# A change to a kernel

A Trainium2 kernel in Tile for eight cores. Each change is traced through the code before it is run; then its result is given, and at the end why.

## The inputs

From the reference program:

~~~python
kernel_name = 'mk_early_fusion_d1_tok_img256_r4_aef951'
~~~

The reference program's inputs, by name, type and shape, before any split over the cores:

~~~text
x: bfloat16 [4, 64, 56, 56]
txt: bfloat16 [4, 77, 64]
L0_tok_W1: bfloat16 [576, 64]
L0_tok_b1: bfloat16 [64]
L0_tok_W2: bfloat16 [64, 576]
L0_tok_b2: bfloat16 [576]
L0_tok_W3: bfloat16 [576, 64]
L0_tok_b3: bfloat16 [64]
L0_attn_W_Q: bfloat16 [64, 64]
L0_attn_W_V: bfloat16 [64, 64]
L0_attn_W_O: bfloat16 [64, 64]
L0_ffn_gate_w: bfloat16 [64, 8]
L0_ffn_gate_b: bfloat16 [8]
L0_ffn_W1: bfloat16 [8, 64, 128]
L0_ffn_b1: bfloat16 [8, 128]
L0_ffn_W2: bfloat16 [8, 128, 64]
L0_ffn_b2: bfloat16 [8, 64]
~~~

## The kernel

This version passes the check below. Parts that the changes do not touch are left out, as marked.

~~~python
import math
import numpy as np
import concourse.bass as bass
from concourse import mybir
F32 = mybir.dt.float32
F16 = mybir.dt.float16
BF16 = mybir.dt.bfloat16
I32 = mybir.dt.int32
ACT = mybir.ActivationFunctionType
ALU = mybir.AluOpType
AX = mybir.AxisListType
ENG = mybir.EngineType
T = 3213
NI = 112
NT = 7
NP = NI + NT
NJ = 14
NC = NP * NJ
BOUNDS = [0, 401, 803, 1204, 1606, 2007, 2409, 2810, 3212, 3213]
W57 = 57
NS_SYNC = 7
C_CN, C_MK, C_MF, C_OH, C_EP, C_IN = 0, 140, 280, 392, 518, 532
C_O126 = 546
C_RSV = C_O126 + NP
C_RB = C_RSV + 126
C_B1 = C_RB + 126
C_BS = C_B1 + NJ
C_BB = C_BS + NJ
C_B2 = C_BB + NJ
C_HM = C_B2 + NJ
C_CT = C_HM + 2
C_END = C_CT + 140
H_TRIG, H_PM, H_IV = 0, 1792, 1792 + 126
H_TRI = H_IV + 19 * NJ
H_END = H_TRI + 128
def input_shard_spec():
    b = ("core_a", "core_b")
    return {"x": (b, None, None, None), "txt": (b, None, None)}
def _tokens(half):
    tok = np.full((NP, NJ), -1, np.int64)
    for p in range(NI):
        tok[p] = 1568 * half + 14 * p + np.arange(NJ)
    if half == 1:
        for p in range(NT):
            tok[NI + p, :11] = 3136 + 11 * p + np.arange(11)
    return tok
# ... lines 47 to 61 left out
    st = np.array(BOUNDS[:-1])
# ... lines 63 to 77 left out
        def put(c, a):
            a = a.reshape(a.shape[0], -1)
            f[: a.shape[0], c : c + a.shape[1]] = a
# ... lines 81 to 132 left out
def _ns_schedule():
    l, cs = 2e-9, []
    for it in range(17):
        if it < 16:
            le = max(l, 0.02)
            a = le + 1.0
            c = 4.0 / (a * a)
            l = min(c * l * (a - l), c * le)
        else:
            a, c = 2.0, 1.0
        cs.append((a, c))
    return cs
def kernel(tc, ins, outs):
# ... lines 146 to 150 left out
    with (
        tc.tile_pool(name="cst", bufs=1) as cst,
        tc.tile_pool(name="wk", bufs=1) as wk,
        tc.tile_pool(name="ch", bufs=2) as ch,
        tc.tile_pool(name="ps2", bufs=3, space=bass.MemoryType.PSUM) as ps2,
        tc.tile_pool(name="ps1", bufs=2, space=bass.MemoryType.PSUM) as ps1,
    ):
        def pbig(name):
            return ps2.tile([128, 2, 512], F32, name=name, tag="big")
        def pone(name, dt=F32):
            return ps1.tile([128, 512 if dt == F32 else 1024], dt, name=name, tag="one")
        V, G_, S_ = nc.vector, nc.gpsimd, nc.scalar
        mm = nc.tensor.matmul
        x = ins["x"]
        idf = cst.tile([128, 128], F32, name="idf")
        wq = cst.tile([64, 64], BF16, name="wq")
        sm_x = cst.tile([128, 28, 56], BF16, name="sm_x")
        hm = cst.tile([128, 2], F32, name="hm")
        halo = cst.tile([128, 1, 56], BF16, name="halo")
        w1s = cst.tile([128, 9, 64], BF16, name="w1s")
        w2 = cst.tile([64, 576], BF16, name="w2")
        w3s = cst.tile([128, 9, 64], BF16, name="w3s")
        b1 = cst.tile([64, 1], BF16, name="b1")
        b2r = cst.tile([128, 9], BF16, name="b2r")
        b3 = cst.tile([64, 1], BF16, name="b3")
        txt = cst.tile([77, 64], BF16, name="txt")
        wv = cst.tile([64, 64], BF16, name="wv")
        wo = cst.tile([64, 64], BF16, name="wo")
        ph = cst.tile([128, H_END], F16, name="ph")
        pf = cst.tile([128, C_END], F32, name="pf")
        fw1 = cst.tile([128, 8, 128], BF16, name="fw1")
        G_.memset(fw1[64:128], 0.0)
        fw2 = cst.tile([128, 8, 64], BF16, name="fw2")
        gw = cst.tile([65, 8], BF16, name="gw")
        fb2 = cst.tile([8, 64], BF16, name="fb2")
        b2v = ins["L0_tok_b2"][:].rearrange("(c k) -> c k", k=9)
        xs = x[0, :, bass.ds(half * 28, 28), :]
        xh = x[0, :, bass.ds(28 - half, 1), :]
        def load_pairs(eng, dst, src):
            s = src.rearrange("(c k) o -> c (k o)", k=9)
            eng.dma_start(out=dst[0:64].rearrange("p k o -> p (k o)"), in_=s)
            eng.dma_start(out=dst[64:128, 0:8].rearrange("p k o -> p (k o)"), in_=s[:, 64:576])
        def phl(t, nm):
            return dict(out=t[:], in_=tb[nm][bass.ds(half, 1), :, :].rearrange("a p c -> (a p) c"))
# ... lines 195 to 199 left out
        for hp in range(2):
# ... lines 201 to 219 left out
        NB = 1 + 31 * W57
        CH = 7 * W57
        warm = cst.tile([128, 512], BF16, name="warm")
        ones1 = cst.tile([1, 128], F32, name="ones1")
        dum = cst.tile([128, 4], F32, name="dum")
        dbuf = cst.tile([128, NB], BF16, name="dbuf")
        ebuf = cst.tile([128, NB], BF16, name="ebuf")
        idb = cst.tile([128, 128], BF16, name="idb")
        idh = cst.tile([128, 128], F16, name="idh")
        b1f = cst.tile([64, 1], F32, name="b1f")
        b2s = cst.tile([128, 9], F32, name="b2s")
        b3f = cst.tile([64, 1], F32, name="b3f")
        w2p = cst.tile([128, 9, 64], BF16, name="w2p")
        h1s = [cst.tile([128, 2, CH], F16, name=f"h1_{i}") for i in range(2)]
        wqf = cst.tile([64, 64], F32, name="wqf")
        cen = cst.tile([64, 64], F32, name="cen")
        cenh = cst.tile([64, 64], F16, name="cenh")
        i65 = cst.tile([64, 65], F16, name="i65")
        i65b = cst.tile([64, 65], BF16, name="i65b")
        qkw = cst.tile([64, 128], BF16, name="qkw")
        vw = cst.tile([64, 65], F16, name="vw")
        woT = cst.tile([64, 65], BF16, name="woT")
        mv = wk.tile([64, 65], F32, name="mv")
        eps = cst.tile([128, 1], F32, name="eps")
        blk = cst.tile([128, 2], BF16, name="blk")
        o64 = cst.tile([128, 2], BF16, name="o64")
        hT = cst.tile([64, NC + 2], F16, name="hT")
        hTj = hT[:, 0:NC].rearrange("p (j t) -> p j t", t=NP)
        rs_ = wk.tile([64, 1], F32, name="rs_")
        r1 = wk.tile([1, 2], F32, name="r1")
        alpha = wk.tile([64, 1], F32, name="alpha")
        nal = wk.tile([64, 1], F32, name="nal")
        cs = _ns_schedule()
        cas = [wk.tile([64, 1 if i <= NS_SYNC else 2, 64], F32, name=f"caI{i}") for i in range(17)]
        def rows(buf, p0, r0, n, s):
            a = 1 + r0 * W57 - s
            return buf[p0 : p0 + 64, a : a + n * W57].rearrange("p (r c) -> p r c", c=W57)[:, :, :56]
        def caI_src(i):
            return idf[0:64, 0:64].unsqueeze(1).to_broadcast([64, 1 if i <= NS_SYNC else 2, 64])
# ... lines 259 to 263 left out
        def pfc(c0, w):
            return pf[0:NP, c0 : c0 + NJ * w].rearrange("p (j g) -> p j g", g=w)
        def rsqrt_ops(xin, y, t):
            yi = y.bitcast(I32)
            yield V.tensor_scalar(out=yi, in0=xin.bitcast(I32), scalar1=1, scalar2=None, op0=ALU.logical_shift_right)
            yield V.tensor_scalar(out=yi, in0=yi, scalar1=-1, scalar2=0x5F3759DF, op0=ALU.mult, op1=ALU.add)
            for _ in range(2):
                yield V.tensor_tensor(out=t, in0=y, in1=y, op=ALU.mult)
                yield V.scalar_tensor_tensor(out=t, in0=t, scalar=-0.5, in1=xin, op0=ALU.mult, op1=ALU.mult)
                yield V.scalar_tensor_tensor(out=y, in0=t, scalar=1.5, in1=y, op0=ALU.add, op1=ALU.mult)
        HC = NC // 2
        qk = wk.tile([NP, NJ, 2, 64], BF16, name="qk")
        rt = wk.tile([NP, NJ, 2, 2, 64], BF16, name="rt")
        sqh = wk.tile([128, 834], BF16, name="sqh")
        sqq = wk.tile([128, 4, 417], BF16, name="sqq")
        st = wk.tile([NP, 3 * NJ], F32, name="st")
        rk = wk.tile([NP, 3 * NJ], F32, name="rk")
        rtmp = wk.tile([NP, 3 * NJ], F32, name="rtmp")
        nn = wk.tile([NP, 3 * NJ], F32, name="nn")
        n3 = wk.tile([NP, NJ, 2], F32, name="n3")
        rqk = wk.tile([NP, NJ, 2], F32, name="rqk")
        wi = wk.tile([NP, NJ, 2, 9], BF16, name="wi")
        v = wk.tile([NP, NJ, 65], F16, name="v")
        payload = wk.tile([19, 193], F32, name="payload")
        sgs = wk.tile([9, 2, 2, 64], F32, name="sgs")
        dq = wk.tile([NP, NJ, 64], F32, name="dq")
        dd = wk.tile([NP, NJ], F32, name="dd")
        A = wk.tile([NP, NJ, 10], F32, name="A")
        rsb = wk.tile([NP, 2, 65], F16, name="rsb")
        o16 = wk.tile([126, NP], F16, name="o16")
        rep8 = cst.tile([8, NJ, 8], BF16, name="rep8")
        b2sb = wk.tile([112, 64], F32, name="b2sb")
        b2bd = cst.tile([112, NJ, 64], F16, name="b2bd")
        x2T = wk.tile([128, NC], F16, name="x2T")
        D = wk.tile([NP, NJ, 9], F16, name="D")
        def token_qk(a):
            qq = pbig("qq")
            for k, (ja, n) in enumerate(((a * 7, 4), (a * 7 + 4, 3))):
                for jj in range(n):
                    mm(qq[0:NP, k, jj * 128 : jj * 128 + 128], lhsT=hTj[:, ja + jj, :], rhs=qkw[:], start=True, stop=True, skip_group_check=True)
                S_.copy(out=qk[:, ja : ja + n].rearrange("p j a c -> p (j a c)"), in_=qq[0:NP, k, 0 : n * 128])
            js = slice(a * 7, a * 7 + 7)
            G_.tensor_tensor(out=rt[:, js, :, 1, 32:64], in0=qk[:, js, :, 0:32], in1=tb4(a, 1, 32, 32), op=ALU.mult)
        def tb4(a, k, lo, n):
            return trig[:, k, a * 7 : a * 7 + 7, lo : lo + n].unsqueeze(2).to_broadcast([NP, 7, 2, n])
        def rt_ops(a):
            js = slice(a * 7, a * 7 + 7)
            yield V.tensor_tensor(out=rt[:, js, :, 0, :], in0=qk[:, js], in1=tb4(a, 0, 0, 64), op=ALU.mult)
            yield V.tensor_tensor(out=rt[:, js, :, 1, 0:32], in0=qk[:, js, :, 32:64], in1=tb4(a, 1, 0, 32), op=ALU.mult)
        def squares(a):
            qp = pbig("qp")
            for k in range(2):
                c0 = (2 * a + k) * 417
                mm(qp[:, k, 0:417], lhsT=qkw[:], rhs=hT[:, c0 : c0 + 417], start=True, stop=True)
            S_.activation(out=sqq[:, 2 * a : 2 * a + 2, :], in_=qp[:, :, 0:417], func=ACT.Square)
        def proj_h():
            hcp = pbig("hcp")
            for a in range(2):
                for k, c0 in enumerate((0, 417)):
                    mm(hcp[64 * a : 64 * a + 64, k, 0:417], lhsT=cenh[:], rhs=hT[:, a * HC + c0 : a * HC + c0 + 417], start=True, stop=True)
            S_.activation(out=sqh[:].rearrange("p (k c) -> p k c", k=2), in_=hcp[:, :, 0:417], func=ACT.Square)
        def proj_v():
            vp = pbig("vp")
            for j in range(NJ):
                mm(vp[0:NP, j // 7, (j % 7) * 65 : (j % 7) * 65 + 65], lhsT=hTj[:, j, :], rhs=vw[:], start=True, stop=True, skip_group_check=True)
            hpt["vp"] = vp
        with tc.manual_schedule(engines={ENG.PE, ENG.Activation, ENG.DVE, ENG.Pool}):
            V.memset(warm[:], 0.0)
            V.memset(ones1[:], 1.0)
            V.memset(dbuf[:, 0:1], 0.0)
# ... lines 334 to 338 left out
            def spin(n, w=256):
                for _ in range(n):
                    mm(wp[:, 0, 0:w], lhsT=warm[:, 0:128], rhs=warm[:, 0:w], start=True, stop=True)
# ... lines 342 to 359 left out
            X = wk.tile([64, 64], F32, name="X", tag="X", bufs=2)
            V.tensor_scalar(out=X[:], in0=tA[0:64, 0:64], scalar1=alpha[:], scalar2=None, op0=ALU.mult)
            N = wk.tile([64, 2, 64], F32, name="N", tag="N", bufs=2)
            V.tensor_scalar(out=nal[:], in0=alpha[:], scalar1=float(-c), scalar2=None, op0=ALU.mult)
            V.scalar_tensor_tensor(out=N[:, 0, :], in0=m0[0:64, 0:64], scalar=nal[:], in1=cas[0][:, 0, :], op0=ALU.mult, op1=ALU.add)
            V.tensor_copy(rows(ebuf, 0, 1, 28, 0), sm_x[0:64])
            V.tensor_copy(rows(dbuf, 64, 1, 28, 1), sm_x[64:128])
            V.tensor_copy(rows(ebuf, 64, 1, 28, 55), sm_x[64:128])
            for buf, p0, r, s, m in ((dbuf, 0, 0, 0, 0), (ebuf, 0, 0, 0, 0), (dbuf, 64, 0, 1, 0), (dbuf, 0, 29, 0, 1), (dbuf, 64, 29, 1, 1)):
                V.tensor_scalar(out=rows(buf, p0, r, 1, s), in0=halo[p0 : p0 + 64], scalar1=hm[p0 : p0 + 64, m : m + 1], scalar2=None, op0=ALU.mult)
            for i in range(1, 17):
                a, c = cs[i]
                S_.activation(out=cas[i][:], in_=caI_src(i), func=ACT.Copy, scale=float(c * a))
            G_.memset(w2p[64:128], 0.0)
            G_.memset(i65[:], 1.0 / 64)
            G_.memset(hTj[:, :, NI:NP], 0.0)
            G_.memset(hT[:, NC : NC + 2], 0.0)
            G_.memset(eps[:], 1e-5)
# ... lines 378 to 400 left out
            def ns_steps():
                nonlocal X, N
                for it in range(17):
                    a, c = cs[it]
                    NT_ = N[:, 0, :] if it <= NS_SYNC else N[:, 1, :]
                    last = it == 16
                    if not last:
                        a2, c2 = cs[it + 1]
                        caI = cas[it + 1]
                    w = 1 if it + 1 <= NS_SYNC else 2
                    Nn = None
                    if not last and it != NS_SYNC:
                        Tt = wk.tile([64, 2, 64], F32, name="Tt", bufs=2)
                        V.scalar_tensor_tensor(out=Tt[:, 0:w], in0=N[:, 0:w], scalar=float(-c2 * a), in1=caI[:, 0:w], op0=ALU.mult, op1=ALU.add)
                        n2 = pone("n2")
                        mm(n2[0:64, 0:64], lhsT=NT_, rhs=N[:, 0, :], start=True, stop=True)
                        if w == 2:
                            mm(n2[0:64, 64:128], lhsT=N[:, 0, :], rhs=NT_, start=True, stop=True)
                        Nn = wk.tile([64, 2, 64], F32, name="N", tag="N", bufs=2)
                        V.scalar_tensor_tensor(
                            out=Nn[:, 0:w].rearrange("p a c -> p (a c)"), in0=n2[0:64, 0 : 64 * w], scalar=float(c2 / c),
                            in1=Tt[:, 0:w].rearrange("p a c -> p (a c)"), op0=ALU.mult, op1=ALU.add,
                        )
                    xp_ = pone("xp_")
                    if last:
                        mm(xp_[0:64, 0:64], lhsT=X[:], rhs=NT_, start=True, stop=True)
                    else:
                        mm(xp_[0:64, 0:64], lhsT=NT_, rhs=X[:], start=True, stop=True)
                    if it == NS_SYNC:
                        mm(xp_[0:64, 64:128], lhsT=X[:], rhs=NT_, start=True, stop=True)
                        XX = wk.tile([64, 2, 64], F32, name="XX")
                        V.tensor_copy(XX[:].rearrange("p a c -> p (a c)"), xp_[0:64, 0:128])
                        yield
                        X = XX[:, 0, :]
                        n2 = pone("n2")
                        mm(n2[0:64, 0:64], lhsT=XX[:, 1, :], rhs=wqf[:], start=True, stop=True)
                        mm(n2[0:64, 64:128], lhsT=wqf[:], rhs=XX[:, 1, :], start=True, stop=True)
                        Nn = wk.tile([64, 2, 64], F32, name="N", tag="N", bufs=2)
                        V.scalar_tensor_tensor(out=Nn[:].rearrange("p a c -> p (a c)"), in0=n2[0:64, 0:128], scalar=float(-c2), in1=caI[:].rearrange("p a c -> p (a c)"), op0=ALU.mult, op1=ALU.add)
                    else:
                        X = wk.tile([64, 64], F32, name="X", tag="X", bufs=2)
                        V.tensor_copy(X[:], xp_[0:64, 0:64])
                    N = Nn
                    yield
                pk = pone("pk")
                mm(pk[0:64, 0:64], lhsT=cen[:], rhs=X[:], start=True, stop=True)
                S_.copy(out=qkw[:, 64:128], in_=pk[0:64, 0:64])
                yield
            h1t, hpt, tst, spt = {}, {}, {}, {}
            def h1_mm(pr, lo, hi):
                if lo == 0:
                    h1t[pr] = [pbig("h1p"), None]
                h1p = h1t[pr][0]
                for q in range(lo, hi):
                    cc, m = q // 5, q % 5
                    buf, off, K, tap = pairs[m]
                    o = off + pr * 2 * CH + cc * CH
                    mm(h1p[0:64, cc, 0:CH], lhsT=w1s[0:K, tap, :], rhs=buf[0:K, o : o + CH], start=(m == 0), stop=(m == 4))
                if hi == 10:
                    h1 = h1s[pr]
                    S_.activation(out=h1[0:64], in_=h1p[0:64, :, 0:CH], func=ACT.Relu, bias=b1f[:])
                    h1t[pr][1] = h1
            def sp_mm(u):
                pr, m = u // 5, u % 5
                K, tap = pairs[m][2:]
                sp = pbig("sp")
                for cc in range(2):
                    mm(sp[0:K, cc, 0:CH], lhsT=w2p[:, tap : tap + K // 64, :].rearrange("p k c -> p (k c)"), rhs=h1t[pr][1][:, cc, :], start=True, stop=True)
                s = ch.tile([128, 2 * CH], F16, name="s", bufs=3)
                S_.activation(out=s[0:K].rearrange("p (a c) -> p a c", a=2), in_=sp[0:K, :, 0:CH], func=ACT.Sigmoid, bias=b2s[0:K, tap : tap + 1])
                spt[u] = s
            def ts_mul(u):
                pr, m = u // 5, u % 5
                buf, off, K, tap = pairs[m]
                n0 = off + pr * 2 * CH
                ts = ch.tile([128, 2 * CH], F16, name="ts", bufs=3)
                V.tensor_tensor(out=ts[0:K], in0=spt[u][0:K], in1=buf[0:K, n0 : n0 + 2 * CH], op=ALU.mult)
                tst[u] = ts
            def w3_mm(u):
                pr, m = u // 5, u % 5
                K, tap = pairs[m][2:]
                if m == 0:
                    hpt[pr] = pbig("hp")
                hp = hpt[pr]
                for cc in range(2):
                    mm(hp[0:64, cc, 0:CH], lhsT=w3s[0:K, tap, :], rhs=tst[u][0:K, cc * CH : (cc + 1) * CH], start=(m == 0), stop=(m == 4))
            def h_out(pr):
                for cc in range(2):
                    q = (pr * 2 + cc) * 28
                    o_ = hTj[:, :, q : q + 28].rearrange("p j (r u) -> p r u j", u=4)
                    i_ = hpt[pr][0:64, cc, 0:CH].rearrange("p (r c) -> p r c", c=W57)[:, :, :56].rearrange("p r (u j) -> p r u j", j=NJ)
                    if cc == 0 or pr == 0:
                        S_.activation(out=o_, in_=i_, func=ACT.Identity, bias=b3f[:])
                    else:
                        V.tensor_scalar(out=o_, in0=i_, scalar1=b3f[:], scalar2=None, op0=ALU.add)
            def prep1():
                prep = pbig("prep")
                mm(prep[0:64, 0, 0:65], lhsT=wo[:], rhs=i65b[:], start=True, stop=True)
                mm(prep[0:64, 1, 128:205], lhsT=txt[:], rhs=idb[0:77, 0:77], start=True, stop=True, skip_group_check=True)
                mm(prep[0:64, 1, 0:64], lhsT=cen[:], rhs=wqf[:], start=True, stop=True, skip_group_check=True)
                S_.copy(out=woT[:], in_=prep[0:64, 0, 0:65])
                S_.copy(out=qkw[:, 0:64], in_=prep[0:64, 1, 0:64])
                S_.activation(
                    out=hTj[:, 0:11, NI:NP],
                    in_=prep[0:64, 1, 128:205].rearrange("p (t j) -> p j t", j=11),
                    func=ACT.Copy, scale=hm[0:64, 0:1],
                )
                hpt["prep"] = prep
            def prep2():
                prep = hpt["prep"]
                mm(prep[0:64, 0, 128:193], lhsT=wv[:], rhs=woT[:], start=True, stop=True, skip_group_check=True)
                S_.copy(out=mv[:], in_=prep[0:64, 0, 128:193])
            def prep3():
                prep = hpt["prep"]
                mm(prep[0:64, 0, 256:321], lhsT=cen[:], rhs=mv[:], start=True, stop=True, skip_group_check=True)
                S_.copy(out=vw[:], in_=prep[0:64, 0, 256:321])
            def tok_steps():
                spin(10)
                yield
                spin(6)
                h1_mm(0, 0, 5)
                yield
                h1_mm(0, 5, 10)
                prep1()
                yield
                sp_mm(0)
                h1_mm(1, 0, 3)
                prep2()
                yield
                sp_mm(1)
                h1_mm(1, 3, 6)
                prep3()
                yield
                ts_mul(0)
                h1_mm(1, 6, 10)
                yield
                for u in range(10):
                    if u + 1 < 10:
                        ts_mul(u + 1)
                    if u + 2 < 10:
                        sp_mm(u + 2)
                    w3_mm(u)
                    if u % 5 == 4:
                        h_out(u // 5)
                    yield
                proj_h()
                yield
                proj_v()
                yield
            g1, g2 = ns_steps(), tok_steps()
            live = [g1, g2]
            while live:
                for g in list(live):
                    try:
                        next(g)
                    except StopIteration:
                        live.remove(g)
            squares(0)
            squares(1)
            stp = pone("stp")
            for jj in range(7):
                mm(stp[0:NP, 2 * NJ + jj : 3 * NJ : 7], lhsT=sqh[:, jj * NP : jj * NP + NP], rhs=o64[:], start=True, stop=True, skip_group_check=True)
            token_qk(0)
            sqf = sqq[:].rearrange("p a c -> p (a c)")
            for j in range(NJ):
                mm(stp[0:NP, 2 * j : 2 * j + 2], lhsT=sqf[:, j * NP : j * NP + NP], rhs=blk[:], start=True, stop=True, skip_group_check=True)
            token_qk(1)
            S_.activation(out=dum[0:NP, 1:2], in_=qk[:, 13, 1, 0:1], func=ACT.Exp, scale=0.0)
            V.tensor_scalar(out=st[:, 2 * NJ :], in0=stp[0:NP, 2 * NJ : 3 * NJ], scalar1=1e-5, scalar2=None, op0=ALU.add)
            V.tensor_scalar(out=st[:, 0 : 2 * NJ], in0=stp[0:NP, 0 : 2 * NJ], scalar1=1e-30, scalar2=None, op0=ALU.max)
            chain = rsqrt_ops(st[:], rk[:], rtmp[:])
            fill = [f for a in range(2) for f in (rt_ops(a),)]
            for step, _ in enumerate(chain):
                if step % 2 == 1:
                    g = fill[0] if step < 4 else fill[1]
                    next(g, None)
            for g in fill:
                for _ in g:
                    pass
            V.tensor_tensor(out=nn[:], in0=st[:], in1=rk[:], op=ALU.mult)
            V.scalar_tensor_tensor(
                out=n3[:], in0=nn[:, 2 * NJ :].unsqueeze(2).to_broadcast([NP, NJ, 2]), scalar=1e-8,
                in1=nn[:, 0 : 2 * NJ].rearrange("p (j a) -> p j a", a=2), op0=ALU.mult, op1=ALU.add,
            )
            V.reciprocal(rqk[:], n3[:])
            V.tensor_tensor(
                out=wi[:], in0=opm.unsqueeze(2).to_broadcast([NP, NJ, 2, 9]),
                in1=rqk[:].unsqueeze(3).to_broadcast([NP, NJ, 2, 9]), op=ALU.mult,
            )
            vp = hpt["vp"]
            V.tensor_tensor(
                out=v[:].rearrange("p (a j) c -> p a j c", a=2), in0=vp[0:NP, :, 0:455].rearrange("p a (j c) -> p a j c", c=65),
                in1=rk[:, 2 * NJ :].unsqueeze(2).to_broadcast([NP, NJ, 65]).rearrange("p (a j) c -> p a j c", a=2), op=ALU.mult,
            )
            G_.tensor_tensor(out=dq[:], in0=qk[:, :, 0, :], in1=qk[:, :, 1, :], op=ALU.mult)
            sgq = pone("sgq")
            for a in range(2):
# ... lines 598 to 608 left out
            for j in range(7):
                mm(rps[0:NP, 65:130], lhsT=idh[0:NP, 0:NP], rhs=v[:, j, :], start=False, stop=(j == 6), skip_group_check=True)
            S_.copy(out=rsb[:].rearrange("p a c -> p (a c)"), in_=rps[0:NP, 0:130])
            b2p = pone("b2p")
            mm(b2p[0:112, 0:64], lhsT=rep8[:].rearrange("p j e -> p (j e)"), rhs=fb2[:], start=True, stop=True)
            S_.copy(out=b2sb[:], in_=b2p[0:112, 0:64])
            yp = pbig("yp")
            for a in range(2):
                for jj in range(7):
                    mm(yp[0:NP, a, jj * 65 : jj * 65 + 65], lhsT=hTj[:, a * 7 + jj, :], rhs=i65[:], start=(jj == 0), stop=False, skip_group_check=True)
            Pp = pbig("Pp")
            for a in range(2):
                mm(Pp[0:NP, a, 0:455], lhsT=idh[0:NP, 0:NP], rhs=rsb[:, a, :].unsqueeze(1).to_broadcast([NP, 7, 65]), start=True, stop=False, skip_group_check=True)
                for jj in range(6):
                    mm(Pp[0:NP, a, (jj + 1) * 65 : 455], lhsT=idh[0:NP, 0:NP], rhs=v[:, a * 7 + jj, :].unsqueeze(1).to_broadcast([NP, 6 - jj, 65]), start=False, stop=False, skip_group_check=True)
            V.tensor_reduce(out=dd[:], in_=dq[:], axis=AX.X, op=ALU.add)
            V.tensor_tensor(out=dd[:], in0=dd[:], in1=rqk[:, :, 0], op=ALU.mult)
            V.tensor_tensor(out=A[:, :, 9], in0=dd[:], in1=rqk[:, :, 1], op=ALU.mult)
        slots = wk.tile([19, 8, 193], F32, name="slots")
        groups = [list(range(8))]
        with tc.collective(replica_groups=groups, shared_outs=[slots[:]], sems=1) as cc:
            (recv,) = cc.sems
            cc.remote_dma_broadcast_einops(slots[:], payload[:], remote_sem=recv, repeat="R p f -> S p R f")
            cc.wait_inc(recv, 16, acquire=[slots[:]])
        tots = wk.tile([19, 193], F32, name="tots")
        qrep = wk.tile([64, NJ, 9], F32, name="qrep")
        kT = wk.tile([64, 9], F32, name="kT")
        fbd = wk.tile([126, NJ, 9], F32, name="fbd")
        sbs = wk.tile([126, 2, 65], F32, name="sbs")
        bdm = wk.tile([126, 2, NJ, 65], F16, name="bdm")
        w10 = wk.tile([NP, NJ, 10], F32, name="w10")
        mean = wk.tile([NP, NJ], F32, name="mean")
        dev = wk.tile([NP, NJ, 10], F32, name="dev")
        var = wk.tile([NP, NJ], F32, name="var")
        mx = wk.tile([NP, NJ], F32, name="mx")
        am = wk.tile([NP, NJ, 10], F32, name="am")
        rs = wk.tile([NP, NJ], F32, name="rs")
        rst = wk.tile([NP, NJ], F32, name="rst")
        ee = wk.tile([NP, NJ, 10], F32, name="ee")
        Z = wk.tile([NP, NJ], F32, name="Z")
        pcw = wk.tile([NP, NJ, 9], F32, name="pcw")
        pc = wk.tile([NP, NJ], F32, name="pc")
        p9 = wk.tile([NP, NJ], F32, name="p9")
        dm = wk.tile([NP, NJ, 8], F32, name="dm")
        dTs = wk.tile([126, NP], F16, name="dTs")
        t1 = wk.tile([NP, NJ, 65], F16, name="t1")
        t2 = wk.tile([NP, NJ, 65], F16, name="t2")
        x2 = wk.tile([NP, NJ, 64], F16, name="x2")
        sq = wk.tile([NP, NJ, 64], BF16, name="sq")
        s2 = wk.tile([NP, 3, NJ], F32, name="s2")
        x2h = wk.tile([NP, NJ, 64], F16, name="x2h")
        H2 = [slice(0, 7), slice(7, 14)]
        def yv(a):
            return yp[0:NP, a, 0:455].rearrange("p (j c) -> p j c", c=65)
        def bc(t, js, n):
            return t[:, js].unsqueeze(2).to_broadcast([NP, 7, n])
        region = tc.manual_schedule(engines={ENG.PE, ENG.Activation, ENG.DVE, ENG.Pool})
        with region:
            pmv = slots[:].rearrange("p (b h) f -> p b h f", h=2)[:, bass.ds(pid // 2, 1)]
            V.tensor_tensor(out=tots[:].unsqueeze(1), in0=pmv[:, :, 0, :], in1=pmv[:, :, 1, :], op=ALU.add)
            ftp = pone("ftp")
            nc.tensor.transpose(ftp[0:64, 0:9], tots[0:9, 0:64], idf[0:9, 0:9])
# ... lines 671 to 683 left out
            for k, cc_ in ((1, C_BB), (0, C_BS)):
                G_.tensor_tensor(
                    out=bdm[:, k], in0=sbs[:, k, :].unsqueeze(1).to_broadcast([126, NJ, 65]),
                    in1=pf[0:126, cc_ : cc_ + NJ].unsqueeze(2).to_broadcast([126, NJ, 65]), op=ALU.mult,
                )
            sp2 = pone("sp2")
            def spin2(n):
                for _ in range(n):
                    mm(sp2[:, 0:256], lhsT=warm[:, 0:128], rhs=warm[:, 0:256], start=True, stop=True)
            spin2(12)
            for a in range(2):
                mm(Pp[0:NP, a, 0:455], lhsT=o16[:], rhs=bdm[:, 1, H2[a], :].rearrange("p j c -> p (j c)"), start=False, stop=True, skip_group_check=True)
            spin2(22)
            cn, ct, mk, mf, oh = pfc(C_CN, 10), pfc(C_CT, 10), pfc(C_MK, 10), pfc(C_MF, 8), pfc(C_OH, 9)
            def both(f):
                for js in H2:
                    f(js)
            both(lambda j: V.tensor_tensor(out=w10[:, j], in0=A[:, j], in1=cn[:, j], op=ALU.mult))
            both(lambda j: V.tensor_reduce(out=mean[:, j], in_=w10[:, j], axis=AX.X, op=ALU.add))
# ... lines 703 to 736 left out
            nc.tensor.transpose(dT[0:126, 0:NP], D[:].rearrange("p j g -> p (j g)"), idh[0:NP, 0:NP])
            S_.copy(out=dTs[:], in_=dT[0:126, 0:NP])
            for a, js in enumerate(H2):
                V.tensor_tensor(out=t1[:, js], in0=Pp[0:NP, a, 0:455].rearrange("p (j c) -> p j c", c=65), in1=bc(pc, js, 65), op=ALU.mult)
            for a, js in enumerate(H2):
                for l, rr_ in ((dTs, bdm[:, 0, js]), (idh[0:NP, 0:NP], t1[:, js]), (idh[0:NP, 0:NP], t2[:, js])):
                    mm(yp[0:NP, a, 0:455], lhsT=l[:] if l is dTs else l, rhs=rr_.rearrange("p j c -> p (j c)"), start=False, stop=rr_ is None, skip_group_check=True)
            G_.tensor_tensor(
                out=b2bd[:], in0=b2sb[:].unsqueeze(1).to_broadcast([112, NJ, 64]),
                in1=pf[0:112, C_B2 : C_B2 + NJ].unsqueeze(2).to_broadcast([112, NJ, 64]), op=ALU.mult,
            )
            mt = wk.tile([NP, NJ], F32, name="mt")
# ... lines 749 to 770 left out
        def bc8(t):
            return t.unsqueeze(2).to_broadcast([NP, NJ, 8])
        g0 = wk.tile([NP, NJ, 8], F32, name="g0")
        gm = wk.tile([NP, NJ], F32, name="gm")
        th = wk.tile([NP, NJ, 8], F32, name="th")
        g1 = wk.tile([NP, NJ, 8], F32, name="g1")
        ge = wk.tile([NP, NJ, 8], F32, name="ge")
        gz = wk.tile([NP, NJ], F32, name="gz")
        cw = wk.tile([NP, NJ, 8], F32, name="cw")
        cwh = wk.tile([NP, NJ, 8], F16, name="cwh")
        cwT = wk.tile([112, NP], F16, name="cwT")
        grp = [(0, 4), (4, 3), (7, 3), (10, 4)]
        GT = [wk.tile([128, 8, nj * NP], F16, name=f"G{i}") for i, (_, nj) in enumerate(grp)]
        osb = wk.tile([NP, NJ, 64], BF16, name="osb")
        sy = wk.tile([NP, NJ, 8, 64], F16, name="sy")
        def up_gelu(gi, e2):
            j0, nj = grp[gi]
            n = nj * NP
            up = pbig("up")
            for k in range(2):
                mm(up[:, k, 0:n], lhsT=fw1[:, 2 * e2 + k, :], rhs=x2T[:, j0 * NP : j0 * NP + n], start=True, stop=True)
            S_.activation(out=GT[gi][:, 2 * e2 : 2 * e2 + 2, :], in_=up[:, :, 0:n], func=ACT.Gelu)
        def down(j):
            gi = max(i for i in range(4) if grp[i][0] <= j)
            jj = j - grp[gi][0]
            yy = pone("yy")
            for e in range(8):
                mm(yy[0:NP, e * 64 : e * 64 + 64], lhsT=GT[gi][:, e, jj * NP : (jj + 1) * NP], rhs=fw2[:, e, :], start=True, stop=True, skip_group_check=True)
            V.tensor_tensor(out=sy[:, j], in0=yy[0:NP].rearrange("p (e c) -> p e c", c=64), in1=cw[:, j, :].unsqueeze(2).to_broadcast([NP, 8, 64]), op=ALU.mult)
        def red(gi):
            j0, nj = grp[gi]
            a, jo = j0 // 7, j0 % 7
            dst = yv(a)[:, jo : jo + nj, 0:64]
            mm(dst, lhsT=cwT[:], rhs=b2bd[:, j0 : j0 + nj, :], start=False, stop=False, skip_group_check=True)
            for e in range(8):
                mm(dst, lhsT=idh[0:NP, 0:NP], rhs=sy[:, j0 : j0 + nj, e, :], start=False, stop=(e == 7), skip_group_check=True)
            V.tensor_copy(osb[:, j0 : j0 + nj], dst)
        def send(i, j0, j1):
            n = (j1 - j0) * 64
            every = wk.tile([NP, 8, n], BF16, name=f"every{i}")
            src = osb[:, j0:j1].rearrange("p j c -> p (j c)")
            with tc.collective(replica_groups=groups, shared_outs=[every[:]], sems=1) as cc:
                (recv,) = cc.sems
                cc.remote_dma_broadcast_einops(every[:], src, remote_sem=recv, repeat="R p f -> S p R f")
                cc.wait_inc(recv, 16, acquire=[every[:]])
            ev = every[:].rearrange("p (b h) f -> p b h f", h=2)
            for hf in range(2):
                o = out[:, 1568 * hf : 1568 * hf + 1568, :].rearrange("b (p j) c -> p b (j c)", j=NJ)
                eng = nc.sync if hf or i == 0 else nc.scalar
                eng.dma_start(out=o[:, :, j0 * 64 : j1 * 64], in_=ev[0:NI, :, hf, :])
            o = out[:, 3136:3213, :].rearrange("b (p j) c -> p b (j c)", j=11)
            n = (min(j1, 11) - j0) * 64
            nc.gpsimd.dma_start(out=o[:, :, j0 * 64 : j0 * 64 + n], in_=ev[NI:NP, :, 1, 0:n])
# ... lines 824 to 843 left out
        def gate_T():
            cwTp = pone("cwTp", F16)
            nc.tensor.transpose(cwTp[0:112, 0:NP], cwh[:].rearrange("p j e -> p (j e)"), idh[0:NP, 0:NP])
            V.tensor_copy(cwT[:], cwTp[0:112, 0:NP])
        with tc.manual_schedule(engines={ENG.PE, ENG.Activation, ENG.DVE}):
# ... lines 849 to 869 left out
            up_gelu(3, 2)
            down(6)
            up_gelu(3, 3)
            red(1)
            down(7)
            down(8)
            down(9)
            red(2)
        send(0, 0, 10)
        with tc.manual_schedule(engines={ENG.PE, ENG.Activation, ENG.DVE}):
            for j in range(10, 14):
                down(j)
            red(3)
        send(1, 10, 14)
~~~

## The check

Each version is built for the chip and then run in the instruction-level simulator with its race detector on. The run must end, and the outputs must be finite and agree with the reference within bounds. A version can fail by a data race, a semaphore race, a deadlock, NaN or inf, wrong values, a read of memory that it has not written, or a refusal by the build. The simulator fills memory that was never written with NaN and refuses most reads of bytes that still belong to an earlier tile. Tile gives a tile its slot at its first write; tiles of one tag take their slots in the order in which the code first writes them, while other ready work may be reordered; a deadlock over slots is found when the kernel is built.

## Change 1, to the kernel above

~~~diff
--- before.py
+++ after.py
@@ -152,11 +152,14 @@
         tc.tile_pool(name="cst", bufs=1) as cst,
         tc.tile_pool(name="wk", bufs=1) as wk,
         tc.tile_pool(name="ch", bufs=2) as ch,
-        tc.tile_pool(name="ps2", bufs=3, space=bass.MemoryType.PSUM) as ps2,
+        tc.tile_pool(name="ps2", bufs=2, space=bass.MemoryType.PSUM) as ps2,
         tc.tile_pool(name="ps1", bufs=2, space=bass.MemoryType.PSUM) as ps1,
+        tc.tile_pool(name="psy", bufs=2, space=bass.MemoryType.PSUM) as psy,
     ):
         def pbig(name):
             return ps2.tile([128, 2, 512], F32, name=name, tag="big")
+        def phalf(name):
+            return psy.tile([128, 512], F32, name=name, tag="y")
         def pone(name, dt=F32):
             return ps1.tile([128, 512 if dt == F32 else 1024], dt, name=name, tag="one")
         V, G_, S_ = nc.vector, nc.gpsimd, nc.scalar
@@ -301,7 +304,10 @@
             for k, (ja, n) in enumerate(((a * 7, 4), (a * 7 + 4, 3))):
                 for jj in range(n):
                     mm(qq[0:NP, k, jj * 128 : jj * 128 + 128], lhsT=hTj[:, ja + jj, :], rhs=qkw[:], start=True, stop=True, skip_group_check=True)
-                S_.copy(out=qk[:, ja : ja + n].rearrange("p j a c -> p (j a c)"), in_=qq[0:NP, k, 0 : n * 128])
+                if a == 0:
+                    V.tensor_copy(qk[:, ja : ja + n].rearrange("p j a c -> p (j a c)"), qq[0:NP, k, 0 : n * 128])
+                else:
+                    S_.copy(out=qk[:, ja : ja + n].rearrange("p j a c -> p (j a c)"), in_=qq[0:NP, k, 0 : n * 128])
             js = slice(a * 7, a * 7 + 7)
             G_.tensor_tensor(out=rt[:, js, :, 1, 32:64], in0=qk[:, js, :, 0:32], in1=tb4(a, 1, 32, 32), op=ALU.mult)
         def tb4(a, k, lo, n):
@@ -323,9 +329,9 @@
                     mm(hcp[64 * a : 64 * a + 64, k, 0:417], lhsT=cenh[:], rhs=hT[:, a * HC + c0 : a * HC + c0 + 417], start=True, stop=True)
             S_.activation(out=sqh[:].rearrange("p (k c) -> p k c", k=2), in_=hcp[:, :, 0:417], func=ACT.Square)
         def proj_v():
-            vp = pbig("vp")
+            vp = [phalf("vp0"), phalf("vp1")]
             for j in range(NJ):
-                mm(vp[0:NP, j // 7, (j % 7) * 65 : (j % 7) * 65 + 65], lhsT=hTj[:, j, :], rhs=vw[:], start=True, stop=True, skip_group_check=True)
+                mm(vp[j // 7][0:NP, (j % 7) * 65 : (j % 7) * 65 + 65], lhsT=hTj[:, j, :], rhs=vw[:], start=True, stop=True, skip_group_check=True)
             hpt["vp"] = vp
         with tc.manual_schedule(engines={ENG.PE, ENG.Activation, ENG.DVE, ENG.Pool}):
             V.memset(warm[:], 0.0)
@@ -362,13 +368,14 @@
             N = wk.tile([64, 2, 64], F32, name="N", tag="N", bufs=2)
             V.tensor_scalar(out=nal[:], in0=alpha[:], scalar1=float(-c), scalar2=None, op0=ALU.mult)
             V.scalar_tensor_tensor(out=N[:, 0, :], in0=m0[0:64, 0:64], scalar=nal[:], in1=cas[0][:, 0, :], op0=ALU.mult, op1=ALU.add)
-            V.tensor_copy(rows(ebuf, 0, 1, 28, 0), sm_x[0:64])
             V.tensor_copy(rows(dbuf, 64, 1, 28, 1), sm_x[64:128])
             V.tensor_copy(rows(ebuf, 64, 1, 28, 55), sm_x[64:128])
             for buf, p0, r, s, m in ((dbuf, 0, 0, 0, 0), (ebuf, 0, 0, 0, 0), (dbuf, 64, 0, 1, 0), (dbuf, 0, 29, 0, 1), (dbuf, 64, 29, 1, 1)):
                 V.tensor_scalar(out=rows(buf, p0, r, 1, s), in0=halo[p0 : p0 + 64], scalar1=hm[p0 : p0 + 64, m : m + 1], scalar2=None, op0=ALU.mult)
             for i in range(1, 17):
                 a, c = cs[i]
+                if i == 3:
+                    S_.copy(out=rows(ebuf, 0, 1, 28, 0), in_=sm_x[0:64])
                 S_.activation(out=cas[i][:], in_=caI_src(i), func=ACT.Copy, scale=float(c * a))
             G_.memset(w2p[64:128], 0.0)
             G_.memset(i65[:], 1.0 / 64)
@@ -447,6 +454,10 @@
                 S_.copy(out=qkw[:, 64:128], in_=pk[0:64, 0:64])
                 yield
             h1t, hpt, tst, spt = {}, {}, {}, {}
+            def spin3(n):
+                w3p = pbig("w3p")
+                for _ in range(n):
+                    mm(w3p[:, 0, 0:256], lhsT=warm[:, 0:128], rhs=warm[:, 0:256], start=True, stop=True)
             def h1_mm(pr, lo, hi):
                 if lo == 0:
                     h1t[pr] = [pbig("h1p"), None]
@@ -480,40 +491,40 @@
                 pr, m = u // 5, u % 5
                 K, tap = pairs[m][2:]
                 if m == 0:
-                    hpt[pr] = pbig("hp")
+                    hpt[pr] = [phalf("hp0"), phalf("hp1")]
                 hp = hpt[pr]
                 for cc in range(2):
-                    mm(hp[0:64, cc, 0:CH], lhsT=w3s[0:K, tap, :], rhs=tst[u][0:K, cc * CH : (cc + 1) * CH], start=(m == 0), stop=(m == 4))
+                    mm(hp[cc][0:64, 0:CH], lhsT=w3s[0:K, tap, :], rhs=tst[u][0:K, cc * CH : (cc + 1) * CH], start=(m == 0), stop=(m == 4))
             def h_out(pr):
                 for cc in range(2):
                     q = (pr * 2 + cc) * 28
                     o_ = hTj[:, :, q : q + 28].rearrange("p j (r u) -> p r u j", u=4)
-                    i_ = hpt[pr][0:64, cc, 0:CH].rearrange("p (r c) -> p r c", c=W57)[:, :, :56].rearrange("p r (u j) -> p r u j", j=NJ)
+                    i_ = hpt[pr][cc][0:64, 0:CH].rearrange("p (r c) -> p r c", c=W57)[:, :, :56].rearrange("p r (u j) -> p r u j", j=NJ)
                     if cc == 0 or pr == 0:
                         S_.activation(out=o_, in_=i_, func=ACT.Identity, bias=b3f[:])
                     else:
                         V.tensor_scalar(out=o_, in0=i_, scalar1=b3f[:], scalar2=None, op0=ALU.add)
             def prep1():
-                prep = pbig("prep")
-                mm(prep[0:64, 0, 0:65], lhsT=wo[:], rhs=i65b[:], start=True, stop=True)
-                mm(prep[0:64, 1, 128:205], lhsT=txt[:], rhs=idb[0:77, 0:77], start=True, stop=True, skip_group_check=True)
-                mm(prep[0:64, 1, 0:64], lhsT=cen[:], rhs=wqf[:], start=True, stop=True, skip_group_check=True)
-                S_.copy(out=woT[:], in_=prep[0:64, 0, 0:65])
-                S_.copy(out=qkw[:, 0:64], in_=prep[0:64, 1, 0:64])
+                prep = [phalf("prepA"), phalf("prepB")]
+                mm(prep[0][0:64, 0:65], lhsT=wo[:], rhs=i65b[:], start=True, stop=True)
+                mm(prep[1][0:64, 128:205], lhsT=txt[:], rhs=idb[0:77, 0:77], start=True, stop=True, skip_group_check=True)
+                mm(prep[1][0:64, 0:64], lhsT=cen[:], rhs=wqf[:], start=True, stop=True, skip_group_check=True)
+                S_.copy(out=woT[:], in_=prep[0][0:64, 0:65])
+                S_.copy(out=qkw[:, 0:64], in_=prep[1][0:64, 0:64])
                 S_.activation(
                     out=hTj[:, 0:11, NI:NP],
-                    in_=prep[0:64, 1, 128:205].rearrange("p (t j) -> p j t", j=11),
+                    in_=prep[1][0:64, 128:205].rearrange("p (t j) -> p j t", j=11),
                     func=ACT.Copy, scale=hm[0:64, 0:1],
                 )
                 hpt["prep"] = prep
             def prep2():
                 prep = hpt["prep"]
-                mm(prep[0:64, 0, 128:193], lhsT=wv[:], rhs=woT[:], start=True, stop=True, skip_group_check=True)
-                S_.copy(out=mv[:], in_=prep[0:64, 0, 128:193])
+                mm(prep[0][0:64, 128:193], lhsT=wv[:], rhs=woT[:], start=True, stop=True, skip_group_check=True)
+                S_.copy(out=mv[:], in_=prep[0][0:64, 128:193])
             def prep3():
                 prep = hpt["prep"]
-                mm(prep[0:64, 0, 256:321], lhsT=cen[:], rhs=mv[:], start=True, stop=True, skip_group_check=True)
-                S_.copy(out=vw[:], in_=prep[0:64, 0, 256:321])
+                mm(prep[0][0:64, 256:321], lhsT=cen[:], rhs=mv[:], start=True, stop=True, skip_group_check=True)
+                S_.copy(out=vw[:], in_=prep[0][0:64, 256:321])
             def tok_steps():
                 spin(10)
                 yield
@@ -543,37 +554,45 @@
                     if u % 5 == 4:
                         h_out(u // 5)
                     yield
+                    if u == 9:
+                        spin3(4)
                 proj_h()
                 yield
-                proj_v()
-                yield
             g1, g2 = ns_steps(), tok_steps()
+            step = 0
             live = [g1, g2]
             while live:
                 for g in list(live):
                     try:
                         next(g)
+                        if g is g1 and step in (2, 3, 4, 5):
+                            next(g)
+                        if g is g1 and g2 not in live:
+                            spin3(3)
                     except StopIteration:
                         live.remove(g)
+                step += 1
+            token_qk(0)
             squares(0)
             squares(1)
+            proj_v()
             stp = pone("stp")
             for jj in range(7):
                 mm(stp[0:NP, 2 * NJ + jj : 3 * NJ : 7], lhsT=sqh[:, jj * NP : jj * NP + NP], rhs=o64[:], start=True, stop=True, skip_group_check=True)
-            token_qk(0)
+            token_qk(1)
             sqf = sqq[:].rearrange("p a c -> p (a c)")
             for j in range(NJ):
                 mm(stp[0:NP, 2 * j : 2 * j + 2], lhsT=sqf[:, j * NP : j * NP + NP], rhs=blk[:], start=True, stop=True, skip_group_check=True)
-            token_qk(1)
             S_.activation(out=dum[0:NP, 1:2], in_=qk[:, 13, 1, 0:1], func=ACT.Exp, scale=0.0)
+            chain = rsqrt_ops(st[:], rk[:], rtmp[:])
+            fill = [rt_ops(0), rt_ops(1)]
+            for _ in fill[0]:
+                pass
             V.tensor_scalar(out=st[:, 2 * NJ :], in0=stp[0:NP, 2 * NJ : 3 * NJ], scalar1=1e-5, scalar2=None, op0=ALU.add)
             V.tensor_scalar(out=st[:, 0 : 2 * NJ], in0=stp[0:NP, 0 : 2 * NJ], scalar1=1e-30, scalar2=None, op0=ALU.max)
-            chain = rsqrt_ops(st[:], rk[:], rtmp[:])
-            fill = [f for a in range(2) for f in (rt_ops(a),)]
             for step, _ in enumerate(chain):
                 if step % 2 == 1:
-                    g = fill[0] if step < 4 else fill[1]
-                    next(g, None)
+                    next(fill[1], None)
             for g in fill:
                 for _ in g:
                     pass
@@ -588,10 +607,12 @@
                 in1=rqk[:].unsqueeze(3).to_broadcast([NP, NJ, 2, 9]), op=ALU.mult,
             )
             vp = hpt["vp"]
-            V.tensor_tensor(
-                out=v[:].rearrange("p (a j) c -> p a j c", a=2), in0=vp[0:NP, :, 0:455].rearrange("p a (j c) -> p a j c", c=65),
-                in1=rk[:, 2 * NJ :].unsqueeze(2).to_broadcast([NP, NJ, 65]).rearrange("p (a j) c -> p a j c", a=2), op=ALU.mult,
-            )
+            for a in range(2):
+                js = slice(a * 7, a * 7 + 7)
+                V.tensor_tensor(
+                    out=v[:, js], in0=vp[a][0:NP, 0:455].rearrange("p (j c) -> p j c", c=65),
+                    in1=rk[:, 2 * NJ + a * 7 : 2 * NJ + a * 7 + 7].unsqueeze(2).to_broadcast([NP, 7, 65]), op=ALU.mult,
+                )
             G_.tensor_tensor(out=dq[:], in0=qk[:, :, 0, :], in1=qk[:, :, 1, :], op=ALU.mult)
             sgq = pone("sgq")
             for a in range(2):
@@ -612,15 +633,6 @@
             b2p = pone("b2p")
             mm(b2p[0:112, 0:64], lhsT=rep8[:].rearrange("p j e -> p (j e)"), rhs=fb2[:], start=True, stop=True)
             S_.copy(out=b2sb[:], in_=b2p[0:112, 0:64])
-            yp = pbig("yp")
-            for a in range(2):
-                for jj in range(7):
-                    mm(yp[0:NP, a, jj * 65 : jj * 65 + 65], lhsT=hTj[:, a * 7 + jj, :], rhs=i65[:], start=(jj == 0), stop=False, skip_group_check=True)
-            Pp = pbig("Pp")
-            for a in range(2):
-                mm(Pp[0:NP, a, 0:455], lhsT=idh[0:NP, 0:NP], rhs=rsb[:, a, :].unsqueeze(1).to_broadcast([NP, 7, 65]), start=True, stop=False, skip_group_check=True)
-                for jj in range(6):
-                    mm(Pp[0:NP, a, (jj + 1) * 65 : 455], lhsT=idh[0:NP, 0:NP], rhs=v[:, a * 7 + jj, :].unsqueeze(1).to_broadcast([NP, 6 - jj, 65]), start=False, stop=False, skip_group_check=True)
             V.tensor_reduce(out=dd[:], in_=dq[:], axis=AX.X, op=ALU.add)
             V.tensor_tensor(out=dd[:], in0=dd[:], in1=rqk[:, :, 0], op=ALU.mult)
             V.tensor_tensor(out=A[:, :, 9], in0=dd[:], in1=rqk[:, :, 1], op=ALU.mult)
@@ -659,7 +671,7 @@
         x2h = wk.tile([NP, NJ, 64], F16, name="x2h")
         H2 = [slice(0, 7), slice(7, 14)]
         def yv(a):
-            return yp[0:NP, a, 0:455].rearrange("p (j c) -> p j c", c=65)
+            return yp[a][0:NP, 0:455].rearrange("p (j c) -> p j c", c=65)
         def bc(t, js, n):
             return t[:, js].unsqueeze(2).to_broadcast([NP, 7, n])
         region = tc.manual_schedule(engines={ENG.PE, ENG.Activation, ENG.DVE, ENG.Pool})
@@ -690,10 +702,19 @@
             def spin2(n):
                 for _ in range(n):
                     mm(sp2[:, 0:256], lhsT=warm[:, 0:128], rhs=warm[:, 0:256], start=True, stop=True)
-            spin2(12)
+            yp = [phalf("yp0"), phalf("yp1")]
+            for a in range(2):
+                for jj in range(7):
+                    mm(yp[a][0:NP, jj * 65 : jj * 65 + 65], lhsT=hTj[:, a * 7 + jj, :], rhs=i65[:], start=(jj == 0), stop=False, skip_group_check=True)
+            Pp = pbig("Pp")
+            for a in range(2):
+                mm(Pp[0:NP, a, 0:455], lhsT=idh[0:NP, 0:NP], rhs=rsb[:, a, :].unsqueeze(1).to_broadcast([NP, 7, 65]), start=True, stop=False, skip_group_check=True)
+                for jj in range(6):
+                    mm(Pp[0:NP, a, (jj + 1) * 65 : 455], lhsT=idh[0:NP, 0:NP], rhs=v[:, a * 7 + jj, :].unsqueeze(1).to_broadcast([NP, 6 - jj, 65]), start=False, stop=False, skip_group_check=True)
+            spin2(6)
             for a in range(2):
                 mm(Pp[0:NP, a, 0:455], lhsT=o16[:], rhs=bdm[:, 1, H2[a], :].rearrange("p j c -> p (j c)"), start=False, stop=True, skip_group_check=True)
-            spin2(22)
+            spin2(16)
             cn, ct, mk, mf, oh = pfc(C_CN, 10), pfc(C_CT, 10), pfc(C_MK, 10), pfc(C_MF, 8), pfc(C_OH, 9)
             def both(f):
                 for js in H2:
@@ -740,7 +761,7 @@
                 V.tensor_tensor(out=t1[:, js], in0=Pp[0:NP, a, 0:455].rearrange("p (j c) -> p j c", c=65), in1=bc(pc, js, 65), op=ALU.mult)
             for a, js in enumerate(H2):
                 for l, rr_ in ((dTs, bdm[:, 0, js]), (idh[0:NP, 0:NP], t1[:, js]), (idh[0:NP, 0:NP], t2[:, js])):
-                    mm(yp[0:NP, a, 0:455], lhsT=l[:] if l is dTs else l, rhs=rr_.rearrange("p j c -> p (j c)"), start=False, stop=rr_ is None, skip_group_check=True)
+                    mm(yp[a][0:NP, 0:455], lhsT=l[:] if l is dTs else l, rhs=rr_.rearrange("p j c -> p (j c)"), start=False, stop=rr_ is None, skip_group_check=True)
             G_.tensor_tensor(
                 out=b2bd[:], in0=b2sb[:].unsqueeze(1).to_broadcast([112, NJ, 64]),
                 in1=pf[0:112, C_B2 : C_B2 + NJ].unsqueeze(2).to_broadcast([112, NJ, 64]), op=ALU.mult,
@@ -783,6 +804,7 @@
         GT = [wk.tile([128, 8, nj * NP], F16, name=f"G{i}") for i, (_, nj) in enumerate(grp)]
         osb = wk.tile([NP, NJ, 64], BF16, name="osb")
         sy = wk.tile([NP, NJ, 8, 64], F16, name="sy")
+        sy4 = wk.tile([NP, NJ, 4, 64], F16, name="sy4")
         def up_gelu(gi, e2):
             j0, nj = grp[gi]
             n = nj * NP
@@ -797,13 +819,14 @@
             for e in range(8):
                 mm(yy[0:NP, e * 64 : e * 64 + 64], lhsT=GT[gi][:, e, jj * NP : (jj + 1) * NP], rhs=fw2[:, e, :], start=True, stop=True, skip_group_check=True)
             V.tensor_tensor(out=sy[:, j], in0=yy[0:NP].rearrange("p (e c) -> p e c", c=64), in1=cw[:, j, :].unsqueeze(2).to_broadcast([NP, 8, 64]), op=ALU.mult)
+            G_.tensor_tensor(out=sy4[:, j], in0=sy[:, j, 0:4], in1=sy[:, j, 4:8], op=ALU.add)
         def red(gi):
             j0, nj = grp[gi]
             a, jo = j0 // 7, j0 % 7
             dst = yv(a)[:, jo : jo + nj, 0:64]
             mm(dst, lhsT=cwT[:], rhs=b2bd[:, j0 : j0 + nj, :], start=False, stop=False, skip_group_check=True)
-            for e in range(8):
-                mm(dst, lhsT=idh[0:NP, 0:NP], rhs=sy[:, j0 : j0 + nj, e, :], start=False, stop=(e == 7), skip_group_check=True)
+            for e in range(4):
+                mm(dst, lhsT=idh[0:NP, 0:NP], rhs=sy4[:, j0 : j0 + nj, e, :], start=False, stop=(e == 3), skip_group_check=True)
             V.tensor_copy(osb[:, j0 : j0 + nj], dst)
         def send(i, j0, j1):
             n = (j1 - j0) * 64
@@ -873,11 +896,14 @@
             red(1)
             down(7)
             down(8)
+        send(0, 0, 7)
+        with tc.manual_schedule(engines={ENG.PE, ENG.Activation, ENG.DVE}):
             down(9)
+            down(10)
             red(2)
-        send(0, 0, 10)
+        send(1, 7, 10)
         with tc.manual_schedule(engines={ENG.PE, ENG.Activation, ENG.DVE}):
-            for j in range(10, 14):
+            for j in range(11, 14):
                 down(j)
             red(3)
-        send(1, 10, 14)
+        send(2, 10, 14)
~~~

### Trace

1. The diff in order.
 - Pools: `ps2` goes from 3 to 2 slots of two banks; new `psy` has 2 one-bank slots (tag "y"); `ps1` stays at 2.
 - `token_qk(0)`: its evacuation of `qq` moves to VectorE.
 - `proj_v`, `hp`, `prep`, `yp`: from two-bank `pbig` tiles to pairs of `phalf`.
 - The `ebuf` copy for partitions 0-63 moves to ScalarE at `i == 3`.
 - `spin3`: dummy matmuls into a `pbig`.
 - Driver: extra `next(g1)` at steps 2-5; `token_qk`, `squares`, `proj_v` reordered; rotary fill reordered.
 - `v` is written in two halves.
 - `yp`/`Pp` accumulation starts move into the second region; spin counts shrink.
 - `sy4` is a GpSimd pair sum; `red` adds 4 terms.
 - Sends: three ranges, 0-7, 7-10, 10-14.

2. PSUM space: `ps2` 2 × 2 = 4 banks, `ps1` 2, `psy` 2, total 8. The Trainium skill's PSUM page gives 8 banks of 2 KiB per partition. It fits exactly. The new SBUF tile `sy4` is 14·4·64·2 = 7168 bytes per partition; the `every` tiles still total 8·896·2 = 14336 bytes. The large tiles are `GT` 26432, `sy` 14336, `rt` 7168 and `dbuf`/`ebuf` about 7 KiB, so growth is small.

3. Can tag "y" deadlock? First writes run prepA, prepB, hp0, hp1 (pr 0), hp0, hp1 (pr 1), vp0, vp1, yp0, yp1. prepB is last read by the `hTj` activation in `prep1`, prepA by `S_.copy(out=vw[:]...)` in `prep3`. `prep3` runs in the fifth tok step, `w3_mm(0)` in the seventh. `hpt[1]` opens at u=5, after `h_out(0)` at u=4. vp follows `h_out(1)` at u=9. yp opens in the next region, after both `v` multiplies. Every pair is fully read, in program order, before the next pair's first write.

4. Can "big" run short with two slots? `wp` is last written by `spin(6)`, before `h1_mm(0, 0, 5)` takes the other slot. `sp_mm(0)` takes `wp`'s slot; h1p of pr 1 takes the slot freed by the Relu of pr 0. That h1p stays open over q = 0..9 while `sp_mm(1)` needs one slot: sp 0's, freed by its sigmoid. `sp_mm(2)` starts only after h1p 1 is closed. At u=9 `spin3` takes one with no reader, then `hcp`, `qq`, `qp` come and go. No trip needs three.

5. In the second region, `Pp` holds one slot until `t1` is made. Formerly `yp` and `Pp` held two of three, leaving one; now `Pp` holds one of two, leaving one. During `up_gelu` formerly 3 − 1 = 2 were free, and now 2 are. From `Pp`'s first write on, any hidden `pbig` has the same number available. Lines 342-359 and 378-400 are left out; whether they hold two `pbig` beside `wp` cannot be read, and `tA` and `m0` are indexed two-dimensionally, unlike a `pbig`.

6. Does the split change accumulation? In `yp[a]` the matmul with `start=(jj == 0)` clears its bank's bits, and jj 1..6 write disjoint columns with bits clear, so they overwrite. Later adds accumulate. The PSUM page's zero region is one bank, so yp0 and yp1 are independent, as the two halves were. In prepA, column group 128:193 has `start=True` after 0:65 was written: bits only are cleared, data stays, and nothing accumulates there. `hp[cc]` runs m=0..4 alone in its bank.

7. Are there bank conflicts between engines? In `h_out(1)` ScalarE reads hp0 and VectorE reads hp1, different banks. In `token_qk(0)` VectorE reads bank k=0 while PE writes k=1. Tile orders same-tile overlaps by semaphores.

8. Does moving the `ebuf` copy break `h1_mm`? ScalarE writes rows 1-28 of partitions 0-63; VectorE's halo writes row 0 there and its other copy uses partitions 64-127. These are disjoint. `h1_mm` comes later in code and the dependence on `ebuf` is tracked. Shapes are [64, 28, 56] on both sides.

9. The driver: g1 yields 19 times (17 iterations, one extra at it=7, one at the end). Steps 0-1 take 2, steps 2-5 take 8, steps 6-14 take 9, so step 15 ends it. No second `next` meets the end. g2 yields 6 + 10 + 1 = 17, ending at step 17. Thus `g2 not in live` never holds with g1 live, and that `spin3(3)` is dead code. X and N with `bufs=2` keep the same order inside g1.

10. Are operands ready in the reordered tail? `token_qk(0)` needs `qkw` columns 64:128, written at g1's end, and 0:64, from `prep1`; both precede. `vw` is from `prep3`. `chain = rsqrt_ops(...)` is a generator, so its first instruction is emitted only at `enumerate(chain)`, after both `st` writes. `rt_ops(0)` is drained beforehand; `rt_ops(1)` has two instructions, taken at steps 1 and 3. The `dum` activation reads `qk[:, 13]`, written by `token_qk(1)` just before it. All are covered.

11. `v[:, js]` for a=0 takes rk 28:35, for a=1 35:42; `vp[a]` supplies 455 columns as 7×65. All 14 columns are written. `rsb` and `v` are complete before the moved `Pp` matmuls, and `o16`'s addition follows them. `t1` reads `Pp` after `stop=True`. Whether hidden lines 671-683 use `yp` before it is assigned cannot be read; the visible reader `yv` is called through its closure later.

12. `sy4`: GpSimd reads and writes SBUF only, legal by the skill's rule that it has no PSUM access. Each `down(j)` writes `sy4[:, j]`; e=0..3 are paired with 4..7. `red` needs j0..j0+nj−1: for `red(2)`, down 7, 8, 9; for `red(3)`, 10-13. The sum equals the old eight terms except for one F16 rounding. Pool is absent from that region's manual engines, so Tile schedules the add, and the semaphore edge from VectorE remains. A collective wait placed ahead of it on Pool depends on peers' earlier columns only, so it forms no cycle.

13. Sends: `red(1)` is printed and `red(0)` is in left-out lines, as needed before. Columns 0:7, 7:10 and 10:14 cover all 14. The text widths are 7·64, 3·64 and (11−10)·64: eleven in total. `down(10)` runs after `up_gelu(3, 3)`. `send(1)`'s ScalarE DMA now precedes another region, whose work does not feed it. Each send has its own `every{i}` and `recv`, awaited to 16 within its collective.

14. No fault follows from the printed lines. The riskiest new access is the reuse of two "y" slots by hp0/hp1 after prep, closed by `prep3`'s copy into `vw` preceding `w3_mm(0)`. Remaining doubt is over left-out users of `pbig` and a fourth collective. The forecast is that it passes.

Verdict before the run: it passes the check (chance of passing: 80 in 100).

### Result

The version passed the check.

## Why change 1 passed

A near version deadlocked:

~~~text
concourse.bass_interp.DeadlockException: Deadlock detected!
Tile sp_462 (needed by I-463, InstMatmult from kernel.py::479) is waiting for a slot of tag 'big' of pool 'ps2' (bufs=2); all of that tag's slots are held by h1p_441, prep_409.
If the tiles on a line above must be live at the same time, raise bufs= for their tag or give some of them another tag.
Core 0, ins I-464, InstMatmult from kernel.py::479 deadlocked waiting for instruction I-463, InstMatmult from kernel.py::479 to start in instruction I-464
Core 0, ins I-466, InstActivation from kernel.py::481 deadlocked waiting for instruction I-464, InstMatmult from kernel.py::479 to complete in instruction I-466
[cut]
~~~

From that version to this one:

~~~diff
--- before.py
+++ after.py
@@ -506,13 +506,13 @@
                         V.tensor_scalar(out=o_, in0=i_, scalar1=b3f[:], scalar2=None, op0=ALU.add)
             def prep1():
-                prep = pbig("prep")
-                mm(prep[0:64, 0, 0:65], lhsT=wo[:], rhs=i65b[:], start=True, stop=True)
-                mm(prep[0:64, 1, 128:205], lhsT=txt[:], rhs=idb[0:77, 0:77], start=True, stop=True, skip_group_check=True)
-                mm(prep[0:64, 1, 0:64], lhsT=cen[:], rhs=wqf[:], start=True, stop=True, skip_group_check=True)
-                S_.copy(out=woT[:], in_=prep[0:64, 0, 0:65])
-                S_.copy(out=qkw[:, 0:64], in_=prep[0:64, 1, 0:64])
+                prep = [phalf("prepA"), phalf("prepB")]
+                mm(prep[0][0:64, 0:65], lhsT=wo[:], rhs=i65b[:], start=True, stop=True)
+                mm(prep[1][0:64, 128:205], lhsT=txt[:], rhs=idb[0:77, 0:77], start=True, stop=True, skip_group_check=True)
+                mm(prep[1][0:64, 0:64], lhsT=cen[:], rhs=wqf[:], start=True, stop=True, skip_group_check=True)
+                S_.copy(out=woT[:], in_=prep[0][0:64, 0:65])
+                S_.copy(out=qkw[:, 0:64], in_=prep[1][0:64, 0:64])
                 S_.activation(
                     out=hTj[:, 0:11, NI:NP],
-                    in_=prep[0:64, 1, 128:205].rearrange("p (t j) -> p j t", j=11),
+                    in_=prep[1][0:64, 128:205].rearrange("p (t j) -> p j t", j=11),
                     func=ACT.Copy, scale=hm[0:64, 0:1],
                 )
@@ -520,10 +520,10 @@
             def prep2():
                 prep = hpt["prep"]
-                mm(prep[0:64, 0, 128:193], lhsT=wv[:], rhs=woT[:], start=True, stop=True, skip_group_check=True)
-                S_.copy(out=mv[:], in_=prep[0:64, 0, 128:193])
+                mm(prep[0][0:64, 128:193], lhsT=wv[:], rhs=woT[:], start=True, stop=True, skip_group_check=True)
+                S_.copy(out=mv[:], in_=prep[0][0:64, 128:193])
             def prep3():
                 prep = hpt["prep"]
-                mm(prep[0:64, 0, 256:321], lhsT=cen[:], rhs=mv[:], start=True, stop=True, skip_group_check=True)
-                S_.copy(out=vw[:], in_=prep[0:64, 0, 256:321])
+                mm(prep[0][0:64, 256:321], lhsT=cen[:], rhs=mv[:], start=True, stop=True, skip_group_check=True)
+                S_.copy(out=vw[:], in_=prep[0][0:64, 256:321])
             def tok_steps():
                 spin(10)
~~~

The narrowest place is tag "big" once `ps2` falls to `bufs=2`. While `h1_mm(1, 0, 3)`, `h1_mm(1, 3, 6)` and `h1_mm(1, 6, 10)` fill the second `h1p`, that tile holds one slot until its Relu, issued at `hi == 10`. `sp_mm(1)` is issued in between and needs the other slot.

The near version kept `prep = pbig("prep")`. Its last read is `S_.copy(out=vw[:], in_=prep[0:64, 0, 256:321])` in `prep3()`, which the code writes after `sp_mm(1)`. The message fits: `sp_462` waits for tag 'big' with both slots held by `h1p_441` and `prep_409`. The message does not name the trip, but the code does: only `sp_mm(0)` and `sp_mm(1)` are written while `prep` is open, and at `sp_mm(0)` the other tile is the first `h1p`, whose Relu is already issued and frees it. So this is the `sp` of `sp_mm(1)`. The PE order then puts the rest of `h1_mm` and `prep3` behind the blocked matmul, so neither holder is released. Tile finds this while building, so no program reaches a chip.

In this version `prep = [phalf("prepA"), phalf("prepB")]` takes tag "y" in `psy`. Only `h1p` and one `sp` then share "big", and each `sp` is freed by its own sigmoid. The two "y" slots are read out by `prep3()` before `hpt[pr] = [phalf("hp0"), phalf("hp1")]` is first written at `w3_mm(0)`.

The trace in hindsight. The forecast was right. Step 4 decided it, with step 3 for tag "y": `sp_mm(1)` finds the slot freed by the sigmoid of `sp` 0 while the second `h1p` stays open. The near run shows the same span failing with `prep` in "big".

Step 5's counts stand: before `t1`, `yp` and `Pp` held two of three slots, which left 1; during `up_gelu`, `yp` alone held one, which left 2.

Step 2 has one wrong number: the `GT` tiles take 8·1666·2 = 26656 bytes per partition, not 26432. Its conclusion does not depend on it.

Steps 12 and 13 misplace the collective wait. `cc.wait_inc` here only declares the count of 16 and executes nothing on Pool; the later reads of `every`, named in `acquire=`, wait for it. A read of `every` on Pool, the `nc.gpsimd.dma_start` in `send`, can still wait ahead of a later `sy4` add, but it depends on peers' earlier columns only, so step 12's finding of no cycle holds.

Step 9's counts hold: 19 yields, ending at step 15, against 17.

The pass settles the doubts of steps 5 and 11 about left-out lines and step 14's about a fourth collective, in the checker.

To carry over. When a PSUM pool loses a slot, list at each first write of the tag which tiles still have a later read or write in program order; if every slot is held by a tile whose last use needs work written behind that first write on the same engine, with that engine's order fixed by `tc.manual_schedule`, as the copy in `prep3` needs its matmul, no slot is ever freed.
